# A change to a kernel

A Trainium2 kernel in Tile for eight cores. Each change is traced through the code before it is run; then its result is given, and at the end why.

## The inputs

From the reference program:

~~~python
kernel_name = 'mk_xattn_seq_d2_seqx_r8_20038a'
~~~

The reference program's inputs, by name, type and shape, before any split over the cores:

~~~text
x: bfloat16 [64, 64, 256]
ctx_2048: bfloat16 [64, 64, 256]
L0_xattn_Wg: bfloat16 [32, 64]
L0_xattn_bg: bfloat16 [32]
L0_xattn_Wtheta: bfloat16 [32, 64]
L0_xattn_btheta: bfloat16 [32]
L0_xattn_Wphi: bfloat16 [32, 64]
L0_xattn_bphi: bfloat16 [32]
L0_xattn_Wz: bfloat16 [64, 32]
L0_xattn_bz: bfloat16 [64]
L0_xattn_gamma: bfloat16 [64]
L0_xattn_beta: bfloat16 [64]
L1_xattn_ln1_w: bfloat16 [256]
L1_xattn_ln1_b: bfloat16 [256]
L1_xattn_ln2_w: bfloat16 [256]
L1_xattn_ln2_b: bfloat16 [256]
L1_xattn_maa_x: bfloat16 [256]
L1_xattn_maa_w1: bfloat16 [256, 160]
L1_xattn_maa_w2: bfloat16 [5, 32, 256]
L1_xattn_maa_stack: bfloat16 [5, 256]
L1_xattn_time_decay: bfloat16 [256]
L1_xattn_decay_w1: bfloat16 [256, 64]
L1_xattn_decay_w2: bfloat16 [64, 256]
L1_xattn_faaaa: bfloat16 [32, 8]
L1_xattn_Wr: bfloat16 [256, 256]
L1_xattn_Wk: bfloat16 [256, 256]
L1_xattn_Wv: bfloat16 [256, 256]
L1_xattn_Wg: bfloat16 [256, 256]
L1_xattn_Wo: bfloat16 [256, 256]
L1_xattn_gn_w: bfloat16 [256]
L1_xattn_gn_b: bfloat16 [256]
L1_xattn_ffn_maa_k: bfloat16 [256]
L1_xattn_ffn_maa_r: bfloat16 [256]
L1_xattn_ffn_Wk: bfloat16 [256, 256]
L1_xattn_ffn_Wr: bfloat16 [256, 256]
L1_xattn_ffn_Wv: bfloat16 [256, 256]
~~~

## The kernel

This version passes the check below.

~~~python
import ml_dtypes
import numpy as np
import concourse.bass as bass
from concourse import mybir
from concourse.kernels.custom_comms.operand import get_peer_info
from concourse.libnrt import PhysicalAddress, logical_to_physical_core_id
ALU = mybir.AluOpType
AF = mybir.ActivationFunctionType
AX = mybir.AxisListType
BF = mybir.dt.bfloat16
F32 = mybir.dt.float32
B, C, CI, E = 8, 64, 32, 256
EPS = 1e-5
GROUPS = [list(range(8))]
def input_shard_spec():
    ranks = ("core_a", "core_b", "hbm")
    return {"x": (ranks, None, None), "ctx_2048": (ranks, None, None)}
def _constants():
    p = np.arange(128)
    ident = np.eye(128)
    blk = (p[:, None] // 8 == p[None, :] // 8).astype(np.float64)
    cols = {}
    parts = []
    at = 0
    def put(name, a):
        nonlocal at
        cols[name] = (at, at + a.shape[1])
        parts.append(a)
        at += a.shape[1]
    put("ident", ident)
    put("ones", np.ones((128, 128)))
    put("mean", np.full((128, 128), 1 / 256))
    put("ctr", ident - 1 / 256)
    put("nmean", np.full((128, 128), -1 / 256))
    put("blk", blk)
    put("blkm", blk / 8)
    put("c8", ident - blk / 8)
    for d in range(8):
        put(f"ce{d}", blk * ((p[None, :] % 8 == d) - 1 / 8))
    return np.concatenate(parts, 1).astype(ml_dtypes.bfloat16), cols
def kernel(tc, ins, outs):
    nc = tc.nc
    V, S, G, T = nc.vector, nc.scalar, nc.gpsimd, nc.tensor
    mm = T.matmul
    table, cols = _constants()
    ctab = nc.inline_tensor(table, name="ctab")
    L0 = lambda n: ins["L0_xattn_" + n]
    L1 = lambda n: ins["L1_xattn_" + n]
    with tc.sbuf_pool(name="w", bufs=1) as wp:
        qbc = lambda ap: ap.rearrange("p q (b c) -> p q b c", b=B)
        def ps(shape, dtype=F32):
            return pp.tile(shape, dtype, name="mm")
        def sb(name, shape, dtype=BF):
            return wp.tile(shape, dtype, name=name)
        w0 = tc.sbuf_pool(name="w0", bufs=1)
        t0 = tc.sbuf_pool(name="t0", bufs=2)
        w0p, tp = w0.__enter__(), t0.__enter__()
        def sb0(name, shape, dtype=BF):
            return w0p.tile(shape, dtype, name=name)
        xa = sb0("xa", [128, 4, E])
        ca = sb0("ca", [128, 4, E])
        wph = sb0("wph", [32, 2, 64])
        wth = sb0("wth", [32, 2, 64])
        wg0 = sb0("wg0", [32, 2, 64])
        bph = sb0("bph", [32, 1])
        wz = sb0("wz", [64, 32])
        con = sb("con", [128, table.shape[1]])
        K = lambda n: con[:, cols[n][0] : cols[n][1]]
        dup = lambda ap: ap.unsqueeze(1).to_broadcast([32, 2, 64])
        nc.sync.dma_start(out=wph[:], in_=dup(L0("Wphi")[:, :]))
        nc.scalar.dma_start(out=wth[:], in_=dup(L0("Wtheta")[:, :]))
        nc.sync.dma_start(out=ca[:], in_=ins["ctx_2048"].rearrange("b c e -> (b c) e").rearrange("(g p) e -> p g e", p=128))
        nc.scalar.dma_start(out=con[:, 0:256], in_=ctab[:, 0:256])
        nc.sync.dma_start(out=xa[:], in_=ins["x"].rearrange("b c e -> (b c) e").rearrange("(g p) e -> p g e", p=128))
        nc.scalar.dma_start(out=bph[:], in_=L0("bphi").rearrange("(a b) -> a b", b=1))
        nc.sync.dma_start(out=wz[:], in_=L0("Wz")[:, :])
        nc.scalar.dma_start(out=wg0[:], in_=dup(L0("Wg")[:, :]))
        wraw = {}
        for i, n in enumerate(("Wv", "Wk", "Wr", "Wg", "Wo", "ffn_Wk", "ffn_Wr", "ffn_Wv")):
            wraw[n] = sb("r_" + n, [128, 2, E])
            nc.sync.dma_start(out=wraw[n][:], in_=L1(n).rearrange("(k p) e -> p k e", p=128))
        amat = sb0("amat", [128, 2, 64])
        gmat = sb0("gmat", [128, 2, 64])
        gz = sb0("gz", [128, 4, 2, 2, 66])
        V.memset(amat[:], 0.0)
        V.memset(gmat[:], 0.0)
        G.memset(gz[:, :, :, :, 64:65], 1.0)
        S.preload_act_table_set("exp_and_others")
        vr = sb("vr", [32, E])
        names = ["ln1_w", "ln1_b", "ln2_w", "ln2_b", "maa_x", "time_decay", "gn_w", "gn_b", "ffn_maa_k", "ffn_maa_r"]
        row = {n: i for i, n in enumerate(names)}
        for n, i in row.items():
            G.dma_start(out=vr[i : i + 1, :], in_=L1(n).rearrange("(a e) -> a e", a=1))
        row["u"] = 10
        G.dma_start(out=vr[10:11, :], in_=L1("faaaa").rearrange("h s -> (h s)").rearrange("(a e) -> a e", a=1))
        row["stack"] = 11
        G.dma_start(out=vr[11:16, :], in_=L1("maa_stack")[:, :])
        for j in range(2):
            G.dma_start(out=vr[16 + 8 * j : 24 + 8 * j, :], in_=ins["ctx_2048"][:, j, :])
        gb = sb("gb", [128, 2, 64])
        G.dma_start(out=gb[:, 0], in_=L0("gamma").rearrange("(a e) -> a e", a=1).to_broadcast([128, 64]))
        G.dma_start(out=gb[:, 1], in_=L0("beta").rearrange("(a e) -> a e", a=1).to_broadcast([128, 64]))
        s0 = sb("s0", [128, 2, B, 8])
        for h in range(2):
            G.dma_start(
                out=s0[:, h],
                in_=ins["ctx_2048"]
                .rearrange("b c e -> b (c e)")[:, 512 + 1024 * h : 1536 + 1024 * h]
                .rearrange("b (p d) -> p b d", d=8),
            )
        w1 = sb("w1", [128, 2, 384])
        V.memset(w1[:].bitcast(F32), 0.0)
        w2 = sb("w2", [128, 3, E])
        V.memset(w2[:].bitcast(F32), 0.0)
        oneb = sb("oneb", [128, 1], F32)
        V.memset(oneb[:], 0.0)
        for half in range(2):
            V.memset(oneb[64 * half + 32 : 64 * half + 33], 30.0)
        for h in range(2):
            nc.sync.dma_start(
                out=w1[:, h, 0:320].rearrange("p (i k) -> p i k", k=64)[:, :, 0:32],
                in_=L1("maa_w1")[128 * h : 128 * h + 128, :].rearrange("p (i k) -> p i k", k=32),
            )
        for half in range(2):
            n = 3 - half
            nc.sync.dma_start(
                out=w2[64 * half : 64 * half + 32, 0:n, :],
                in_=L1("maa_w2")[half::2].rearrange("i k e -> k i e"),
            )
            nc.sync.dma_start(
                out=w2[64 * half + 32 : 64 * half + 33, 0:n, :], in_=L1("maa_stack")[half::2].unsqueeze(0),
            )
        dw1 = sb("dw1", [128, 2, 64])
        nc.sync.dma_start(out=dw1[:], in_=L1("decay_w1").rearrange("(h p) o -> p h o", h=2))
        dw2 = sb("dw2", [65, E])
        nc.sync.dma_start(out=dw2[64:65, :], in_=L1("time_decay").rearrange("(a e) -> a e", a=1))
        nc.sync.dma_start(out=dw2[0:64, :], in_=L1("decay_w2")[:, :])
        nc.sync.dma_start(out=con[:, 256:], in_=ctab[:, 256:])
        pp0 = tc.psum_pool(name="ps0", bufs=3)
        pq0 = pp0.__enter__()
        p0 = lambda tag, shape, bufs, dtype=F32: pq0.tile(shape, dtype, name=tag, bufs=bufs)
        idle = sb0("idle", [128, 512])
        V.memset(idle[:], 0.0)
        pwarm = p0("t", [128, 512], 2)
        for i in range(10):
            mm(pwarm[:], lhsT=idle[:, 0:128], rhs=idle[:], start=True, stop=True)
        pa = p0("f", [128, 66], 4)
        mm(pa[:, 0:64], lhsT=wph[:].rearrange("k a b -> k (a b)"), rhs=wth[:, 0], start=True, stop=True)
        mm(pa[:, 64:65], lhsT=wth[:].rearrange("k a b -> k (a b)"), rhs=bph[:], start=True, stop=True)
        for j in range(2):
            V.tensor_copy(amat[64 * j : 64 * j + 64, j], pa[64 * j : 64 * j + 64, 0:64])
        qb = sb("qb", [128, 1], F32)
        V.tensor_copy(qb[:], pa[:, 64:65])
        pz = p0("f", [32, 64], 4, BF)
        T.transpose(pz[:], wz[:], K("ident")[0:64, 0:64])
        wzt = sb0("wzt", [32, 64])
        V.tensor_copy(wzt[:], pz[:])
        pm = p0("f", [128, 64], 4)
        mm(pm[:], lhsT=wg0[:].rearrange("k a b -> k (a b)"), rhs=wzt[:].rearrange("k (c q) -> k q c", q=4), start=True, stop=True)
        for j in range(2):
            V.tensor_copy(gmat[64 * j : 64 * j + 64, j], pm[64 * j : 64 * j + 64, :])
        qts = [sb0(f"qt{i}", [128, 2, E]) for i in range(2)]
        for i in range(2):
            pq = p0("f", [128, 2, E], 4)
            mm(pq[:], lhsT=amat[:].rearrange("k a b -> k (a b)"), rhs=ca[:, 2 * i : 2 * i + 2, :], start=True, stop=True)
            S.activation(qts[i][:], pq[:], AF.Identity, bias=qb[:])
        def mix(n, w, i):
            width = w.shape[2]
            cur, prv = sb(f"mc_{n}", [128, 2, width]), sb(f"mp_{n}", [128, 2, width])
            for h in range(2):
                G.tensor_scalar(cur[:, h, 0:width], w[:, h], der[:, i, h : h + 1], None, ALU.mult)
                G.tensor_scalar(prv[:, h, 0:width], w[:, h], col(n, h), None, ALU.mult)
            mixed[n] = (cur, prv)
        wys = sb("wys", [128, 2, 2, 4, 2, 4, 16])
        pstat = p0("stat", [1, 256], 1)
        pairs = B // 2
        pfs, ets = {}, {}
        def scores(g):
            pf = [p0("f", [128, 2, E], 4) for _ in range(2)]
            for h in range(2):
                for bb in range(2):
                    hp = slice(64 * bb, 64 * bb + 64)
                    mm(pf[bb][:, h], lhsT=qts[g // 2][hp, g % 2, h * 128 : h * 128 + 128], rhs=xa[hp, g, :], start=True, stop=True)
                    pfs[g, bb] = pf[bb]
        def top(g, bb):
            nm = tp.tile([128, 2], F32, name="nm", bufs=4)
            V.tensor_reduce(nm[:], pfs[g, bb][:], AX.X, ALU.max, negate=True)
            return nm
        def expo(g, bb, nm):
            et = tp.tile([128, 2, E], BF, name="et", bufs=4)
            for h in range(2):
                S.activation(et[:, h], pfs[g, bb][:, h], AF.Exp, bias=nm[:, h : h + 1])
            ets[g, bb] = et
        def values(g):
            pg = p0("t", [128, 2, 2, 128], 2)
            for gg in range(2):
                for jh in range(2):
                    mm(pg[:, gg, jh], lhsT=xa[:, g + gg, jh * 128 : jh * 128 + 128],
                       rhs=gmat[:].rearrange("k a b -> k (a b)"), start=True, stop=True)
            S.copy(gz[:, g : g + 2].rearrange("p g j b l -> p (g j) b l")[:, :, :, 0:64],
                   pg[:].rearrange("p g j (b l) -> p (g j) b l", b=2))
        def turned(g, bb):
            pt = p0("t", [128, 2, E], 2, BF)
            for jh in range(2):
                for ih in range(2):
                    T.transpose(pt[:, jh, ih * 128 : ih * 128 + 128], ets[g, bb][:, ih, jh * 128 : jh * 128 + 128], K("ident"))
            return pt
        def stats(g):
            pair = wys[:, g // 2].rearrange("p s q h b c -> p s q h (b c)")[:, :, :, :, 32 * (g % 2) : 32 * (g % 2) + 32]
            for h in range(2):
                mm(pstat[:], lhsT=K("ones")[:, 0:1], rhs=pair[:, :, :, h].rearrange("p s q n -> p (s q) n"),
                   start=g + h == 0, stop=g + h == 4)
        scores(0)
        nms = [top(0, bb) for bb in range(2)]
        values(0)
        for bb in range(2):
            expo(0, bb, nms[bb])
        scores(1)
        mixed = {}
        for g in range(pairs):
            nxt = g + 1 < pairs
            if g == 1:
                values(2)
            etts = []
            for bb in range(2):
                pt = turned(g, bb)
                if nxt:
                    nm = top(g + 1, bb)
                ett = tp.tile([128, 2, E], BF, name="ett", bufs=3)
                V.tensor_copy(ett[:], pt[:])
                etts.append(ett)
                if nxt:
                    expo(g + 1, bb, nm)
            pw = p0("w", [128, 2, 2, 65], 1)
            for bb in range(2):
                for ih in range(2):
                    for jh in range(2):
                        mm(pw[:, bb, ih, :], lhsT=etts[bb][:, jh, ih * 128 : ih * 128 + 128], rhs=gz[:, g, jh, bb, 0:65],
                           start=jh == 0, stop=jh == 1)
            if g + 2 < pairs:
                scores(g + 2)
            rc = tp.tile([128, 2, 2, 1], F32, name="rc")
            V.reciprocal(rc[:], pw[:, :, :, 64:65])
            for bb in range(2):
                V.tensor_tensor(
                    wys[:, g // 2, 0, :, :, 2 * (g % 2) + bb, :],
                    pw[:, bb, :, 0:64].rearrange("p h (q c) -> p q h c", q=4),
                    rc[:, bb].unsqueeze(1).to_broadcast([128, 4, 2, 16]), ALU.mult,
                )
            pair = wys[:, g // 2].rearrange("p s q h b c -> p s q h (b c)")[:, :, :, :, 32 * (g % 2) : 32 * (g % 2) + 32]
            S.activation(pair[:, 1], pair[:, 0], AF.Square)
            if g:
                stats(g - 1)
            if g == 1:
                vec = sb("vec", [128, 2, 32], F32)
                vst = sb("vst", [128, 2, 2, B])
                for h in range(2):
                    pv = p0("t", [128, 32], 2, BF)
                    T.transpose(pv[:], vr[:, h * 128 : h * 128 + 128], K("ident")[0:32, 0:32])
                    S.copy(vec[:, h], pv[:])
                    S.copy(vst[:, h].rearrange("p j b -> p (j b)"), pv[:, 16:32])
                col = lambda n, h, i=0: vec[:, h, row[n] + i : row[n] + i + 1]
                der = sb("der", [128, 5, 2], F32)
                for i, n in enumerate(("maa_x", "ffn_maa_k", "ffn_maa_r")):
                    G.tensor_scalar(der[:, i], vec[:, :, row[n]], -1.0, 1.0, ALU.mult, ALU.add)
                for i, n in enumerate(("gn_w", "gn_b")):
                    G.tensor_scalar(der[:, 3 + i], vec[:, :, row[n]], 0.5, None, ALU.mult)
                mix("maa_x", w1, 0)
                lnb = sb("lnb", [128, 2, 2])
                for i, n in enumerate(("ln2_b", "ln1_b")):
                    G.tensor_copy(lnb[:, i], vec[:, :, row[n]])
                    for h in range(2):
                        G.tensor_scalar(vst[:, h, i], vst[:, h, i], col(n, h), None, ALU.subtract)
                lnb2 = lnb[:, 0]
                b1x = sb("b1x", [128, 4, 2, 64])
                G.tensor_copy(b1x[:], lnb[:, 1].unsqueeze(1).unsqueeze(3).to_broadcast([128, 4, 2, 64]))
                blku = sb("blku", [128, 2, 128])
                for h in range(2):
                    G.tensor_scalar(blku[:, h], K("blk"), col("u", h), None, ALU.mult)
        stats(pairs - 1)
        epst = sb("epst", [128, 1], F32)
        G.memset(epst[:], EPS)
        onef = sb("onef", [8, 128], F32)
        G.memset(onef[:], 1.0 / (64 * 256))
        stat = sb("stat", [1, 8, 16], F32)
        V.tensor_reduce(stat[:], pstat[:].rearrange("p (m b c) -> p m c b", b=2, c=16), AX.X, ALU.add)
        every = sb("every", [8, 128], F32)
        spare = sb("spare", [1, 4], F32)
        S.activation(spare[:, 0:1], stat[:, 0, 0:1], AF.Abs_reciprocal_sqrt, bias=epst[0:1])
        with tc.collective(replica_groups=GROUPS, shared_outs=[every[:]], sems=1) as cc:
            (recv,) = cc.sems
            inc = cc.remote_dma_broadcast_einops(every[:], stat[:].rearrange("p m c -> p (m c)"), remote_sem=recv, repeat="R p f -> S (R p) f")
            cc.wait_inc(recv, inc, acquire=[every[:]])
        pp0.__exit__(None, None, None)
        psl = tc.psum_pool(name="ps", bufs=6)
        pp = psl.__enter__()
        wt = {}
        def turn(n, eng, scale=None):
            wt[n] = sb("t_" + n, [128, 2, E])
            pw = ps([128, 2, E], BF)
            for h in range(2):
                for k in range(2):
                    T.transpose(pw[:, h, k * 128 : k * 128 + 128], wraw[n][:, k, h * 128 : h * 128 + 128], K("ident"))
            if scale is not None:
                S.activation(wt[n][:], pw[:], AF.Copy, scale=scale)
            else:
                (V.tensor_copy if eng is V else S.copy)(wt[n][:], pw[:])
        xt = sb("xt", [128, 2, 4, 2, 64])
        for g in range(2):
            px = ps([128, 2, 256], BF)
            for h in range(2):
                for i in range(2):
                    T.transpose(px[:, h, i * 128 : i * 128 + 128], xa[:, 2 * g + i, h * 128 : h * 128 + 128], K("ident"))
            S.copy(xt[:, g], px[:].rearrange("p h (n q) -> p q h n", q=4))
        pcs = [pp.tile([128, 2, 256], F32, name="patt", bufs=2) for _ in range(2)]
        def centre(g, src, first):
            for h in range(2):
                mm(pcs[g][:, h], lhsT=K("ctr"), rhs=src[:, :, h], start=first and h == 0, stop=False)
                mm(pcs[g][:, h], lhsT=K("nmean"), rhs=src[:, :, 1 - h], start=False, stop=not first and h == 1)
        perm = lambda ap: ap.rearrange("p (c q) -> p q c", q=4)
        gexp = sb("gexp", [128, 4, 8, 16])
        G.tensor_copy(gexp[:], perm(gb[:, 0]).unsqueeze(2).to_broadcast([128, 4, 8, 16]))
        wyg = sb("wyg", [128, 2, 512])
        for n in ("Wv", "Wk"):
            turn(n, V)
        for g in range(2):
            V.tensor_tensor(wyg[:, g], wys[:, g, 0].rearrange("p q h b c -> p (q h b c)"),
                            gexp[:].rearrange("p q a c -> p (q a c)"), ALU.mult)
        for n in ("Wr", "Wg"):
            turn(n, V)
        pst = ps([128, 2, 64])
        mm(pst[:].rearrange("p s l -> p (s l)"), lhsT=onef[:], rhs=every[:], start=True, stop=True)
        pb = ps([128, 3])
        for o in range(3):
            for h in range(2):
                mm(pb[:, o : o + 1], lhsT=w1[:, h, 128 * o : 128 * o + 128], rhs=lnb[:, 1, h : h + 1], start=h == 0, stop=h == 1)
        for g in range(2):
            centre(g, xt[:, g], True)
        thb = sb("thb", [128, 3], F32)
        V.tensor_tensor(thb[:], pb[:], oneb[:].to_broadcast([128, 3]), ALU.add)
        mean, msq, var = (sb(f"bn{i}", [128, 64], F32) for i in range(3))
        v4 = lambda ap: ap.rearrange("p (q c) -> p q c", q=4)
        S.activation(msq[:], pst[:, 0], AF.Square)
        V.tensor_tensor(var[:], pst[:, 1], msq[:], ALU.subtract)
        rse = sb("rse", [128, 4, 8, 16])
        S.activation(rse[:], v4(var[:]).unsqueeze(2).to_broadcast([128, 4, 8, 16]), AF.Abs_reciprocal_sqrt, bias=epst[:])
        sh = sb("sh", [128, 3, 4, 16])
        S.copy(sh[:, 0], v4(pst[:, 0]))
        G.tensor_tensor(sh[:, 1], sh[:, 0], perm(gb[:, 0]), ALU.mult)
        G.tensor_tensor(sh[:, 2], sh[:, 1], rse[:, :, 0], ALU.mult)
        G.tensor_tensor(sh[:, 1], perm(gb[:, 1]), sh[:, 2], ALU.subtract)
        t0.__exit__(None, None, None)
        w0.__exit__(None, None, None)
        tpl = tc.sbuf_pool(name="t", bufs=1)
        tp = tpl.__enter__()
        vdram = nc.dram_tensor("vdram", [2, 128, 512], BF)
        fl = lambda ap: ap.rearrange("p q h n -> p (q h n)")
        tds, w4s = [], []
        for g in range(2):
            w4 = sb(f"w4{g}", [128, 4, 8, 16], F32)
            G.memset(w4[:, :, :, 0:1], 0.0)
            w4s.append(w4)
            td = sb(f"td{g}", [65, 4, 64])
            G.memset(td[64:65], 1.0)
            tds.append(td)
        fins = [sb(f"fin{g}", [128, 2, E]) for g in range(2)]
        def late_weights():
            turn("ffn_Wk", S)
            turn("ffn_Wr", S)
            for i, n in ((1, "k"), (2, "r")):
                cur, prv = sb(f"mc_{n}", [128, 2, E]), sb(f"mp_{n}", [128, 2, E])
                w, name = wt["ffn_W" + n], "ffn_maa_" + n
                for h in range(2):
                    S.activation(cur[:, h], w[:, h], AF.Copy, scale=der[:, i, h : h + 1])
                    S.activation(prv[:, h], w[:, h], AF.Copy, scale=col(name, h))
                mixed[name] = (cur, prv)
            turn("Wo", S)
            turn("ffn_Wv", S, 0.5)
            pw = ps([128, 2, E])
            for h in range(2):
                for o in range(2):
                    for k in range(2):
                        mm(pw[:, h, o * 128 : o * 128 + 128], lhsT=wraw["Wo"][:, k, h * 128 : h * 128 + 128],
                           rhs=K("ctr" if k == o else "nmean"), start=k == 0, stop=k == 1)
            S.copy(woc[:], pw[:])
            pb = ps([128, 2])
            for h in range(2):
                for k in range(2):
                    mm(pb[:, h : h + 1], lhsT=wt["ffn_Wk"][:, k, h * 128 : h * 128 + 128], rhs=lnb2[:, k : k + 1], start=k == 0, stop=k == 1)
            S.copy(kb[:], pb[:])
        kb = sb("kb", [128, 2], F32)
        woc = sb("woc", [128, 2, E])
        LOOP = ("ad", "sd", "rsd")
        def one(g):
            def t(name, shape, dtype=BF):
                return tp.tile(shape, dtype, name=f"{name}_{g}", bufs=2 if name in LOOP else 1)
            def rstd(parts, w, n):
                pvar = ps([128, n])
                for i, sq in enumerate(parts):
                    mm(pvar[:], lhsT=w, rhs=sq, start=i == 0, stop=i == len(parts) - 1)
                rs = t("rs", [128, n])
                S.activation(rs[:], pvar[:], AF.Abs_reciprocal_sqrt, bias=epst[:])
                return rs
            zs = t("zs", [128, 4, 2, 64])
            V.tensor_tensor(fl(zs[:]), wyg[:, g], rse[:].rearrange("p q a c -> p (q a c)"), ALU.mult)
            pc = pcs[g]
            centre(g, zs, False)
            yield
            sq = t("sq", [128, 2, 256])
            S.activation(sq[:], pc[:], AF.Square)
            us = t("un", [128, 2, 256])
            for h in range(2):
                V.tensor_scalar(us[:, h], pc[:, h], col("ln1_w", h), None, ALU.mult)
            rs = rstd([sq[:, 0], sq[:, 1]], K("mean"), 256)
            zc = t("zc", [128, 2, 256])
            S.copy(zc[:], pc[:])
            xp = t("xp", [128, 5, 2, 64])
            V.tensor_tensor(
                xp[:, 1:5].rearrange("p q h n -> p h q n"), us[:].rearrange("p h (q n) -> p h q n", q=4),
                rs[:].rearrange("p (q n) -> p q n", q=4).unsqueeze(1).to_broadcast([128, 2, 4, 64]), ALU.mult,
            )
            blocks = xp[:].rearrange("p q h (b c) -> p q (h b) c", b=4)
            V.tensor_copy(
                xp[:, 0].rearrange("p h (b c) -> p h b c", b=4)[:, :, :, 0:1],
                vst[:, :, 1, 4 * g : 4 * g + 4].unsqueeze(3),
            )
            V.tensor_copy(blocks[:, 0, :, 1:16], blocks[:, 4, :, 0:15])
            cur, prv = xp[:, 1:5], xp[:, 0:4]
            sx = t("sx", [128, 4, 2, 64])
            V.tensor_tensor(fl(sx[:]), fl(prv), fl(cur), ALU.subtract)
            xn = t("xn", [128, 4, 2, 64])
            G.tensor_tensor(fl(xn[:]), fl(cur), fl(b1x[:]), ALU.add)
            z = t("z", [128, 2, 4, 64])
            G.tensor_tensor(
                zs[:].rearrange("p q h (b c) -> p q (h b) c", b=4), zs[:].rearrange("p q h (b c) -> p q (h b) c", b=4),
                sh[:, 1].unsqueeze(2).to_broadcast([128, 4, 8, 16]), ALU.add,
            )
            G.tensor_tensor(z[:].rearrange("p h q n -> p q h n"), zs[:], xt[:, g], ALU.add)
            zf = lambda h: z[:, h].rearrange("p q n -> p (q n)")
            if g == 1:
                S.activation(spare[:, 2:3], rs[0:1, 0:1], AF.Exp)
            yield
            wc, wpv = mixed["maa_x"]
            th = t("th", [128, 3, 256])
            for a, b in ((1, 3), (0, 1)):
                pth = ps([128, b - a, 256])
                for o in range(a, b):
                    oo = slice(128 * o, 128 * o + 128)
                    for h in range(2):
                        mm(pth[:, o - a], lhsT=wc[:, h, oo], rhs=cur[:, :, h], start=h == 0, stop=False)
                    for h in range(2):
                        mm(pth[:, o - a], lhsT=wpv[:, h, oo], rhs=prv[:, :, h], start=False, stop=h == 1)
                for o in range(a, b):
                    S.activation(th[:, o], pth[:, o - a], AF.Tanh, bias=thb[:, o : o + 1])
            def mixed_inputs(which):
                pys = []
                for i, *_ in which:
                    py = ps([128, 4, 2, 64])
                    strip = slice(64 * (i % 2), 64 * (i % 2) + 64)
                    for h in range(2):
                        mm(py[:, :, h], lhsT=w2[strip, i // 2, h * 128 : h * 128 + 128], rhs=th[strip, i // 2], start=True, stop=True)
                    pys.append(py)
                out = []
                for (i, via, eng), py in zip(which, pys):
                    y = t(f"y{i}", [128, 4, 2, 64])
                    if via is S:
                        S.copy(y[:], py[:])
                        V.tensor_tensor(fl(y[:]), fl(y[:]), fl(sx[:]), ALU.mult)
                    else:
                        V.tensor_tensor(fl(y[:]), fl(py[:]), fl(sx[:]), ALU.mult)
                    if eng is None:
                        out.append(y)
                        continue
                    x5 = t(f"x5{i}", [128, 4, 2, 64])
                    eng.tensor_tensor(fl(x5[:]), fl(y[:]), fl(xn[:]), ALU.add)
                    out.append(x5)
                return out
            def project(x5, n):
                po = ps([128, 4, 2, 64])
                for h in range(2):
                    for k in range(2):
                        mm(po[:, :, h], lhsT=wt[n][:, k, h * 128 : h * 128 + 128], rhs=x5[:, :, k], start=k == 0, stop=k == 1)
                return po
            yield
            x5v, yw = mixed_inputs(((2, V, V), (1, S, None)))
            yield
            vt = t("vt", [128, 4, 2, 64])
            S.copy(vt[:], project(x5v, "Wv")[:])
            nc.scalar.dma_start(out=vdram[g], in_=fl(vt[:]))
            vrep = t("vrep", [128, 8, 512])
            src = vdram[g].rearrange("(h d) t -> h d t", d=8)
            for i in range(2):
                nc.sync.dma_start(
                    out=vrep[:, 4 * i : 4 * i + 4],
                    in_=src[:, 4 * i : 4 * i + 4].unsqueeze(1).to_broadcast([16, 8, 4, 512]),
                )
            pd = ps([64, 4, 64])
            for i, q in enumerate((3, 0, 2, 1)):
                for x in (xn, yw):
                    for k in range(2):
                        mm(pd[:, i], lhsT=dw1[:, k, :], rhs=x[:, q, k], start=x is xn and k == 0, stop=x is yw and k == 1)
            td = tds[g]
            S.activation(td[0:64].rearrange("p q n -> p (q n)"), pd[:].rearrange("p q n -> p (q n)"), AF.Tanh)
            x5k, x5r = mixed_inputs(((0, S, V), (3, S, G)))
            yield
            pe = ps([128, 4, 2, 64])
            for h in range(2):
                mm(pe[:, :, h], lhsT=dw2[:, h * 128 : h * 128 + 128], rhs=td[:], start=True, stop=True)
            ex = t("ex", [128, 10, 128])
            S.activation(
                ex[:, 2:10].rearrange("p (a b) n -> p a b n", a=2)[:, :, 0:2],
                pe[:].rearrange("p (a b) h n -> p a b (h n)", a=2), AF.Exp,
            )
            kt_ = t("kt", [128, 4, 2, 64])
            S.copy(kt_[:], project(x5k, "Wk")[:])
            V.tensor_tensor(ex[:, 1:5:3], ex[:, 2:4], ex[:, 6:8], ALU.add)
            V.tensor_tensor(ex[:, 8], ex[:, 6], ex[:, 7], ALU.add)
            V.tensor_tensor(ex[:, 0:6:5], ex[:, 2:4], ex[:, 8].unsqueeze(1).to_broadcast([128, 2, 128]), ALU.add)
            e4 = t("e4", [128, 8, 16])
            V.tensor_tensor(e4[:].rearrange("p a c -> p (a c)"), ex[:, 1], ex[:, 4], ALU.add)
            dc = t("dc", [128, 9, 128])
            S.activation(dc[:, 0:3], ex[:, 0:3], AF.Exp, scale=-1.0)
            w4 = w4s[g]
            S.activation(w4[:, :, :, 1:16], e4[:, :, 0:15].unsqueeze(1).to_broadcast([128, 4, 8, 15]), AF.Exp, scale=-1.0)
            S.activation(dc[:, 3:9], ex[:, 3:9], AF.Exp, scale=-1.0)
            q128 = lambda x: x[:].rearrange("p q h n -> p q (h n)")
            kv, vv = q128(kt_), q128(vt)
            kd = t("kd", [128, 4, 128])
            G.tensor_copy(kd[:, 3], kv[:, 3])
            V.tensor_tensor(kd[:, 0:3], kv[:, 0:3], dc[:, 0:3], ALU.mult)
            kdf = kd[:].rearrange("p q n -> p (q n)")
            def outer(i):
                ad = t("ad", [128, 4, 4, 128])
                for j in range(2):
                    V.tensor_tensor(
                        ad[:, 2 * j : 2 * j + 2].rearrange("p d q n -> p d (q n)"), vrep[:, 4 * i + 2 * j : 4 * i + 2 * j + 2],
                        kdf.unsqueeze(1).to_broadcast([128, 2, 512]), ALU.mult,
                    )
                pu = ps([128, 4, 8, 16])
                for q in range(4):
                    mm(pu[:, :, :, 1:16], lhsT=K("ident"),
                       rhs=ad[:, :, q].rearrange("p d (a c) -> p d a c", c=16)[:, :, :, 0:15], start=q == 0, stop=q == 3)
                mm(pu[:, :, :, 0].rearrange("p d (h b) -> p d h b", h=2), lhsT=K("ident"),
                   rhs=s0[:, :, 4 * g : 4 * g + 4, 4 * i : 4 * i + 4].rearrange("p h b d -> p d h b"), start=True, stop=True)
                return pu
            def scan(pu):
                sd = t("sd", [128, 4, 128])
                V.tensor_tensor_scan(
                    sd[:].rearrange("p d n -> p (d n)"), w4[:].rearrange("p d a c -> p (d a c)"),
                    pu[:].rearrange("p d a c -> p (d a c)"), 0.0, ALU.mult, ALU.add,
                )
                return sd
            yield
            rt_ = t("rt", [128, 4, 2, 64])
            S.copy(rt_[:], project(x5r, "Wr")[:])
            rv = q128(rt_)
            (x5g,) = mixed_inputs(((4, S, G),))
            yield
            pu0 = outer(0)
            yield
            rd = t("rd", [128, 4, 128])
            G.tensor_copy(rd[:, 0], rv[:, 0])
            V.tensor_tensor(rd[:, 1:4], rv[:, 1:4], dc[:, 3:6], ALU.mult)
            lag = [t(f"lag{l}", [128, 4 - l, 128]) for l in range(4)]
            V.tensor_tensor(lag[0][:], rv, kv, ALU.mult)
            V.tensor_tensor(lag[1][:], rv[:, 1:4], kv[:, 0:3], ALU.mult)
            G.tensor_tensor(lag[2][:], rv[:, 2:4], kv[:, 0:2], ALU.mult)
            for i in range(2):
                G.tensor_tensor(lag[2][:, i], lag[2][:, i], dc[:, 7 - i], ALU.mult)
            G.tensor_tensor(lag[3][:, 0], rv[:, 3], kv[:, 0], ALU.mult)
            G.tensor_tensor(lag[3][:, 0], lag[3][:, 0], dc[:, 8], ALU.mult)
            sds = [scan(pu0)]
            yield
            po = project(x5g, "Wg")
            tg = t("tg", [128, 4, 2, 64])
            S.activation(tg[:], po[:], AF.Tanh, scale=0.5)
            gs = t("gs", [128, 4, 2, 64])
            V.scalar_tensor_tensor(fl(gs[:]), fl(tg[:]), 1.0, fl(po[:]), ALU.add, ALU.mult)
            gw, gbt = t("y4", [128, 4, 2, 64]), t("gbt", [128, 2, 4, 64])
            pu1 = outer(1)
            if g == 1:
                S.activation(spare[:, 1:2], tg[0:1, 0, 0, 0:1], AF.Abs_reciprocal_sqrt, bias=epst[0:1])
            yield
            patt = pp.tile([128, 4, 128], F32, name="patt", bufs=2)
            for l in range(4):
                pl = ps([128, 4 - l, 128])
                if l:
                    mm(pl[:], lhsT=K("blk"), rhs=lag[l][:], start=True, stop=True)
                else:
                    for h in range(2):
                        hs = slice(64 * h, 64 * h + 64)
                        mm(pl[:, :, hs], lhsT=blku[:, h], rhs=lag[0][:, :, hs], start=True, stop=True)
                lv = t(f"lv{l}", [128, 4 - l, 128])
                if l < 2:
                    S.copy(lv[:], pl[:])
                    V.tensor_tensor(lv[:], lv[:], vv[:, 0 : 4 - l], ALU.mult)
                else:
                    V.tensor_tensor(lv[:], pl[:], vv[:, 0 : 4 - l], ALU.mult)
                mm(patt[:, l:4], lhsT=K("c8"), rhs=lv[:], start=l == 0, stop=False)
            sds.append(scan(pu1))
            yield
            for i in range(2):
                sd = sds[i]
                r2 = t("rsd", [128, 2, 4, 128])
                V.tensor_tensor(r2[:], rd[:].unsqueeze(1).to_broadcast([128, 2, 4, 128]),
                                sd[:, 0:2].unsqueeze(2).to_broadcast([128, 2, 4, 128]), ALU.mult)
                rest = []
                for j, eng in ((2, G), (3, V)):
                    r1 = t(f"rs{j}", [128, 4, 128])
                    eng.tensor_tensor(r1[:], rd[:], sd[:, j].unsqueeze(1).to_broadcast([128, 4, 128]), ALU.mult)
                    rest.append(r1)
                for j, rhs in ((0, r2[:, 0]), (1, r2[:, 1]), (3, rest[1][:]), (2, rest[0][:])):
                    mm(patt[:], lhsT=K(f"ce{4 * i + j}"), rhs=rhs, start=False, stop=i == 1 and j == 2)
                if i == 0:
                    yield
            for h in range(2):
                S.activation(gw[:, :, h], gs[:, :, h], AF.Copy, scale=der[:, 3, h : h + 1])
                S.activation(gbt[:, h], gs[:, :, h], AF.Copy, scale=der[:, 4, h : h + 1])
            yield
            pa2 = patt[:].rearrange("p q n -> p (q n)")
            sq = t("sq", [128, 2, 256])
            ga, ag = t("y3", [128, 4, 2, 64]), t("ag", [128, 2, 4, 64])
            halves = [slice(256 * i, 256 * i + 256) for i in range(2)]
            for c in halves:
                S.activation(sq[:, c.start // 256], pa2[:, c], AF.Square)
            V.tensor_tensor(fl(ga[:]), pa2, fl(gw[:]), ALU.mult)
            pvs = []
            for c in halves:
                pv = ps([128, 256])
                mm(pv[:], lhsT=K("blkm"), rhs=sq[:, c.start // 256], start=True, stop=True)
                pvs.append(pv)
            flat = lambda x, k: x[:, k].rearrange("p q n -> p (q n)")
            px = ps([128, 2, 256])
            for h in range(2):
                hs = slice(h * 128, h * 128 + 128)
                mm(px[:, h], lhsT=K("ident"), rhs=zc[:, h], start=h == 0, stop=False)
                for k in range(2):
                    mm(px[:, h], lhsT=woc[:, k, hs], rhs=flat(gbt, k), start=False, stop=False)
            yield
            for i in range(2):
                rs = t(f"rg{i}", [128, 256])
                S.activation(rs[:], pvs[i][:], AF.Abs_reciprocal_sqrt, bias=epst[:])
                V.tensor_tensor(
                    ag[:, :, 2 * i : 2 * i + 2].rearrange("p h q n -> p q h n"), ga[:, 2 * i : 2 * i + 2],
                    rs[:].rearrange("p (q h n) -> p q h n", q=2, h=2), ALU.mult,
                )
            yield
            for h in range(2):
                for k in range(2):
                    mm(px[:, h], lhsT=woc[:, k, h * 128 : h * 128 + 128], rhs=flat(ag, k), start=False, stop=h + k == 2)
            sq = t("sq", [128, 2, 256])
            S.activation(sq[:], px[:], AF.Square)
            us = t("un", [128, 2, 256])
            for h in range(2):
                V.tensor_scalar(us[:, h], px[:, h], col("ln2_w", h), None, ALU.mult)
            pv = ps([128, 256])
            for h in range(2):
                mm(pv[:], lhsT=K("mean"), rhs=sq[:, h], start=h == 0, stop=h == 1)
            tok = lambda ap, j: ap[:, 128 * j : 128 * j + 128]
            agf = t("x53", [128, 4, 2, 64])[:].rearrange("p (a b) h n -> p a b h n", a=2).rearrange("p a b h n -> p a (b h n)").rearrange("p a (q n) -> p a q n", q=4)
            G.tensor_tensor(agf, ag[:], gbt[:], ALU.add)
            as_tok = lambda x: x[:].rearrange("p (j b) h n -> p j (b h n)", j=2)
            p2b = as_tok(t("y0", [128, 4, 2, 64]))
            rs = t("rs", [128, 256])
            S.activation(rs[:], pv[:], AF.Abs_reciprocal_sqrt, bias=epst[:])
            if g == 1:
                S.activation(spare[:, 3:4], rs[0:1, 0:1], AF.Tanh)
            yield
            xp2 = t("xp2", [128, 2, 5, 64])
            xf = xp2[:].rearrange("p h q n -> p h (q n)")
            V.tensor_tensor(xf[:, :, 64:320], us[:], rs[:].unsqueeze(1).to_broadcast([128, 2, 256]), ALU.mult)
            b2 = xp2[:].rearrange("p h q (b c) -> p h q b c", b=4)
            V.tensor_copy(b2[:, :, 0, :, 0:1], vst[:, :, 0, 4 * g : 4 * g + 4].unsqueeze(3))
            V.tensor_copy(b2[:, :, 0, :, 1:16], b2[:, :, 4, :, 0:15])
            cur2 = lambda h: xf[:, h, 64:320]
            prv2 = lambda h: xf[:, h, 0:256]
            yield
            kc, kp = mixed["ffn_maa_k"]
            kk = t("kk", [128, 2, 256])
            for h in range(2):
                pk = ps([128, 256])
                hs = slice(h * 128, h * 128 + 128)
                for k in range(2):
                    mm(pk[:], lhsT=kc[:, k, hs], rhs=cur2(k), start=k == 0, stop=False)
                for k in range(2):
                    mm(pk[:], lhsT=kp[:, k, hs], rhs=prv2(k), start=False, stop=k == 1)
                S.activation(kk[:, h], pk[:], AF.Relu, bias=kb[:, h : h + 1])
                V.tensor_tensor(kk[:, h], kk[:, h], kk[:, h], ALU.mult)
            yield
            p2x = ps([128, 2, E])
            for j in range(2):
                for k in range(2):
                    mm(p2x[:, j, k * 128 : k * 128 + 128], lhsT=tok(zf(k), j), rhs=K("ident"), start=j + k == 0, stop=False)
                for k in range(2):
                    mm(p2x[:, j], lhsT=tok(flat(agf, k), j), rhs=wt["Wo"][:, k, :], start=False, stop=j + k == 2)
            S.copy(p2b, p2x[:])
            rc_, rp_ = mixed["ffn_maa_r"]
            tr = as_tok(t("y1", [128, 4, 2, 64]))
            for j in range(2):
                pr = ps([128, E])
                for k in range(2):
                    mm(pr[:], lhsT=lnb2[:, k : k + 1].to_broadcast([128, 128]), rhs=wt["ffn_Wr"][:, k, :], start=k == 0, stop=False)
                    mm(pr[:], lhsT=tok(cur2(k), j), rhs=rc_[:, k, :], start=False, stop=False)
                    mm(pr[:], lhsT=tok(prv2(k), j), rhs=rp_[:, k, :], start=False, stop=k == 1)
                S.activation(tr[:, j], pr[:], AF.Tanh, scale=0.5)
            yield
            fin = fins[g]
            uu = as_tok(t("y2", [128, 4, 2, 64]))
            for j in range(2):
                pf = ps([128, E])
                for k in range(2):
                    mm(pf[:], lhsT=tok(kk[:, k], j), rhs=wt["ffn_Wv"][:, k, :], start=k == 0, stop=k == 1)
                V.scalar_tensor_tensor(uu[:, j], tr[:, j], 1.0, pf[:], ALU.add, ALU.mult)
                V.tensor_tensor(fin[:, j], uu[:, j], p2b[:, j], ALU.add)
        runs = [one(0), one(1)]
        order = [0, 1, 0, 1] + [0] * 2 + [0, 1] * 16 + [1] * 2
        for at, g in enumerate(order):
            next(runs[g], None)
            if at == 22:
                late_weights()
        allf = [tp.tile([128, 8, 2 * E], BF, name=f"allf{g}") for g in range(2)]
        orow = outs[0].rearrange("b l e -> (b l) e").rearrange("(r g n t q) e -> g q t n r e", r=8, g=2, t=2, q=2)
        with tc.collective(replica_groups=GROUPS, shared_outs=[a[:] for a in allf], sems=2) as cc:
            for arm in tc.SwitchCoreId([mybir.EngineType.Pool, mybir.EngineType.SP], n=128):
                rank = arm.logical % 8
                first = arm.logical - rank
                peers = [PhysicalAddress.from_phys(logical_to_physical_core_id(first + r)) for r in range(8)]
                to = get_peer_info(arm.pa, peers[0])
                total = sum(get_peer_info(p, peers[0]).peer_dma_mask.bit_count() for p in peers)
                for g in range(2):
                    cc.remote_dma(
                        allf[g][:, rank], fins[g][:].rearrange("p t e -> p (t e)"), remote_sem=cc.sems[g],
                        pid=to.peer_pid, routing_id=to.peer_routing_id, dma_engine_mask=to.peer_dma_mask,
                    )
                if rank == 0:
                    for g in range(2):
                        cc.wait_inc(cc.sems[g], total, acquire=[allf[g][:]])
                        for q in range(2):
                            for i in range(2):
                                nc.sync.dma_start(
                                    out=orow[g, q, i], in_=allf[g][64 * q : 64 * q + 64, :, i * E : i * E + E],
                                )
        psl.__exit__(None, None, None)
        tpl.__exit__(None, None, None)
~~~

## The check

Each version is built for the chip and then run in the instruction-level simulator with its race detector on. The run must end, and the outputs must be finite and agree with the reference within bounds. A version can fail by a data race, a semaphore race, a deadlock, NaN or inf, wrong values, a read of memory that it has not written, or a refusal by the build. The simulator fills memory that was never written with NaN and refuses most reads of bytes that still belong to an earlier tile. Tile gives a tile its slot at its first write; tiles of one tag take their slots in the order in which the code first writes them, while other ready work may be reordered; a deadlock over slots is found when the kernel is built.

## Change 1, to the kernel above

~~~diff
--- before.py
+++ after.py
@@ -713,10 +713,10 @@
                 V.scalar_tensor_tensor(uu[:, j], tr[:, j], 1.0, pf[:], ALU.add, ALU.mult)
                 V.tensor_tensor(fin[:, j], uu[:, j], p2b[:, j], ALU.add)
         runs = [one(0), one(1)]
-        order = [0, 1, 0, 1] + [0] * 2 + [0, 1] * 16 + [1] * 2
+        order = [0, 1, 0, 1] + [0] * 6 + [0, 1] * 12 + [1] * 6
         for at, g in enumerate(order):
             next(runs[g], None)
-            if at == 22:
+            if at == 26:
                 late_weights()
         allf = [tp.tile([128, 8, 2 * E], BF, name=f"allf{g}") for g in range(2)]
         orow = outs[0].rearrange("b l e -> (b l) e").rearrange("(r g n t q) e -> g q t n r e", r=8, g=2, t=2, q=2)
~~~

### Trace

1. Inventory of the diff. One hunk changes `order` from `[0, 1, 0, 1] + [0] * 2 + [0, 1] * 16 + [1] * 2` to `[0, 1, 0, 1] + [0] * 6 + [0, 1] * 12 + [1] * 6`. The same hunk moves the call of `late_weights()` from `at == 22` to `at == 26`. No shape, tag or semaphore is edited. What moves is the program order of the segments of `one(0)` and `one(1)`, the PSUM tags "mm" (6 bufs) and "patt" (2 bufs) that they share, and the point where `kb`, `woc`, the `mixed["ffn_maa_*"]` entries and the late `wt` entries are written.

2. Trip counts. The yields in `one(g)` come: (1) after `centre(g, zs, False)`, (2) after `z`, (3) after `project` is defined, (4) after `yw`, (5) after `x5r`, (6) after `scan` is defined, (7) after `x5g`, (8) after `pu0`, (9) after the first scan, (10) after `pu1`, (11) after the second scan, (12) inside the `i == 0` trip, (13) after `gw`/`gbt`, (14) after the first part of `px`, (15) after `rg`, (16) after `rs` for ln2, (17) after `xp2`, (18) after `kk`, (19) after `tr`. That makes 20 segments. The new list has 4+6+24+6 = 40 entries: g0 gets 2+6+12 = 20 and g1 gets 2+12+6 = 20. Both generators run to their end, so `fins[0]` and `fins[1]` are both written.

3. Place of `late_weights` in each list. Old: index 22 is the ninth 0 of the alternating part (6, 8, ..., 22), so g0 has finished segment 2+2+9 = 13 and g1 segment 10. New: index 26 is the ninth 0 of the part that starts at 10, so g0 has finished segment 2+6+9 = 17 and g1 segment 2+8 = 10. For g0 the call therefore moves past segments 14 to 17.

4. Does any of g0's segments 14 to 17 use a product of `late_weights`? Segment 14 holds `mm(px[:, h], lhsT=woc[:, k, hs], rhs=flat(gbt, k), start=False, stop=False)`. Segment 16 holds `mm(px[:, h], lhsT=woc[:, k, h * 128 : h * 128 + 128], rhs=flat(ag, k), ...)`. The only writer of `woc` in the code is `S.copy(woc[:], pw[:])` inside `late_weights`.

5. Indices for that pair. In the new list g0's segment 14 is its sixth alternating trip, index 10+2*5 = 20; segment 16 is index 24. The write of `woc` comes after index 26. In the old list segment 14 was index 6+2*9 = 24, after the call at 22, so the write preceded every read.

6. Can Python or dependency tracking rescue the read? `woc = sb("woc", [128, 2, E])` stands before `one`, so the name resolves and no KeyError stops the trace. Tile orders accesses by the order in which they are traced: a read traced before the write has no producer, and the later copy is only ordered behind it. The pool `w` has bufs=1 and no other tile is named "woc", so no earlier write fills these bytes under that name. Tile gives the slot at the first write, so at index 20 the tile has neither content nor a slot. The finding is a read of a tile nothing has written; those bytes are NaN, or remains of a closed pool's tiles.

7. The other late products. `mixed["ffn_maa_k"]` and `kb` are first used in segment 18 (g0 at index 28), `wt["Wo"]`, `wt["ffn_Wr"]` and `mixed["ffn_maa_r"]` in segment 19, `wt["ffn_Wv"]` in segment 20. All follow index 26. For g1, segment 14 comes after g1's tenth at index 25, hence later than 26 as well. Only g0's `woc` reads are early.

8. Could PSUM slots jam first? Around index 20, g0 writes two `pv` tiles and `px`; g1's `pu0` follows at 21. The `pv` tiles are read at 22, `pu0` is scanned at 23, and `px` is last read at 24, with the ln2 `pv` the next tile. That is at most four of six slots. At 26 only g1's `pu1` is live. For "patt", `patt` of g0 needs `pcs[0]`, last read in segment 2 at index 2; `pcs[1]` is last read at index 3. No cycle over slots appears.

9. Weighing. The early read of `woc` by g0 is fixed in program order, so it holds on every schedule and for every rank. A NaN in the output would be only its consequence, and the read itself is met first. The forecast is failure by a read of unwritten memory.

Verdict before the run: it reads memory that it has not written, or goes out of bounds (chance of passing: 2 in 100).

### Result

The version read memory that it had not written, or went out of bounds.

~~~text
concourse.bass_interp.WorkerFailure: Worker process crashed during simulation: 1 (exit code 1), 2 (exit code 1), 3 (exit code 1), 4 (exit code 1), 5 (exit code 1), 6 (exit code 1), 7 (exit code 1), 8 (exit code 1)
Worker 1 raised RuntimeError: Attempt to read data for sbuf tensor woc_567 (id: 99) accessed memory that's uninitialized
(The other workers' errors are in this exception's `raised`, and on stderr.)
~~~

## Trying a fix

Steps 4 to 6 found this fault: the message's `woc_567` is `woc`, read at index 20 before its only write. The line at fault is `if at == 26:`. This repair traces `late_weights()` before index 20; `at == 18` restores its old place, right after g0's segment 13.

~~~diff
--- before.py
+++ after.py
@@ -717,5 +717,5 @@
         for at, g in enumerate(order):
             next(runs[g], None)
-            if at == 26:
+            if at == 18:
                 late_weights()
         allf = [tp.tile([128, 8, 2 * E], BF, name=f"allf{g}") for g in range(2)]
~~~

The write of `woc` is now traced before g0's segments 14 and 16, and the other late products are still needed later. At index 18 g1 has finished segment 6 instead of 10. No "mm" tile awaits a read there: `pe` and the projections are consumed, g1's `pu0` comes at 21. So the six slots should turn freely. The new `order`, with g0's long solo run, remains the small risk for a slot cycle. Chance of passing: 94 in 100.

The patched version passed the check.

The run confirms that the order list passes with the call at index 18; the patched version was not run on a chip. The patch cures the fault: the write of `woc` is now traced before both of g0's reads. It gives up only the call at 26. A call after any index from 0 to 19 would also put the write first.

## Why change 1 failed

The rule comes from the code and the stated Tile behaviour: dependencies follow the traced order, so a read traced before its only write has no producer to wait for, and the copy can only follow it. Before the change the call after index 22 stood ahead of g0's segment 14 at index 24, and that protected both sets of `woc` matmuls. The likely reader in the message is segment 14's matmul.

On a chip (not run) the matmuls would load leftover SBUF bytes as weights for g0's tokens, so the output would be harmed too.

The trace in hindsight. The forecast of the change was right. Steps 4 to 6 decided it, and they hold. The recount agrees: 19 yields give 20 segments, 40 entries split 20 and 20, and at the call after 26 g0 has finished 17 segments and g1 10. The result settles that the read of `woc` is met first. Step 8 foresaw no jam over slots, and the build did reach simulation, so no slot deadlock stopped this version. The patched version passed with the same `order`, so the list itself hid no second fault.

To carry over. When a list that interleaves generators is reordered and a one-time setup call is tied to an index in it, compute the index of the first segment reading each of the call's products, and check that the call comes before all of them.
